# A change to a kernel

A Trainium2 kernel in raw Bass. Each change is traced through the code before it is run; then its result is given, and at the end why.

## The inputs

From the reference program:

~~~python
kernel_name = 'mk_seq_postln_d1_jaxref_r8_a663a2'
~~~

The reference program's inputs, by name, type and shape:

~~~text
L0_attn_x: float32 [1, 2048, 256]
L0_attn_Wq: float32 [256, 256]
L0_attn_Wkv_down: float32 [256, 64]
L0_attn_Wk_up: float32 [64, 256]
L0_attn_Wv_up: float32 [64, 256]
L0_ffn_gate_w: float32 [16, 256]
L0_ffn_w1: float32 [16, 176, 256]
L0_ffn_w2: float32 [16, 256, 176]
L0_ffn_w3: float32 [16, 176, 256]
L0_ffn_sw1: float32 [352, 256]
L0_ffn_sw2: float32 [256, 352]
L0_ffn_sw3: float32 [352, 256]
~~~

## The kernel

This version passes the check below. Parts that the changes do not touch are left out, as marked.

~~~python
from contextlib import ExitStack
from itertools import product
import numpy as np
import concourse.bass as bass
from concourse import mybir
F32 = mybir.dt.float32
F32R = mybir.dt.float32r
BF16 = mybir.dt.bfloat16
I32 = mybir.dt.int32
U32 = mybir.dt.uint32
ALU = mybir.AluOpType
ACT = mybir.ActivationFunctionType
AX = mybir.AxisListType
P = 128
HEADS, DH, LATENT = 16, 16, 64
NOPE = DH // 4
# ... lines 17 to 19 left out
CH = 512
TPC = CH // P
GH = 4
UNITS_PER_CHUNK = HEADS // GH
# ... lines 24 to 27 left out
PARTS = ((0, 0), (0, 1), (1, 0))
# ... lines 29 to 34 left out
TURN_BANKS = 4
LAST_MAX_BANKS = TURN_BANKS - 2
RAW_BUFS = 2
INTER = 176
EXPERTS = 16
TOP_K = 2
HALF = INTER // 2
SHARED_INTER = 2 * INTER
GROUPS = (128, 128, 96)
RING = 4
PROB_BUFS = 3
def build_program(nc, t, out):
    S, E = t["x"].shape
    NCH = S // CH
    TT = S // P
    EARLY = TT - TPC
    SLOTS = (S * TOP_K + EXPERTS * (P - 1)) // P
    NG = len(GROUPS)
    SHARED = NCH * NG
    UNITS = NCH * UNITS_PER_CHUNK
    KT = E // P
    SCALE = 1.0 / float(np.sqrt(DH))
    steps = [(u, b) for u in range(UNITS) for b in range(TPC * (u // UNITS_PER_CHUNK + 1))]
    first_step = {}
    for s, (u, b) in enumerate(steps):
        first_step.setdefault(u, s)
    first_step[UNITS] = len(steps)
# ... lines 62 to 76 left out
    NS = len(steps)
# ... lines 78 to 85 left out
    at = NS
    for u in reversed(range(UNITS)):
        at = min(at, first_step[u] - MAX_AHEAD)
        for bank in reversed(max_banks(u)):
# ... lines 90 to 95 left out
    at = NS
    for c in reversed(range(NCH)):
        for job in reversed(projection_jobs(c)):
# ... lines 99 to 106 left out
        after = last_bank_at[u] + 1 if last_bank_at[u] >= 0 else -1
# ... lines 108 to 126 left out
    LAST_C = NCH - 1
    FREE_AT = next(s for s in aux_at if ("rope", LAST_C, 7) in aux_at[s]) + 3
    TURN_AT = first_step[UNITS - 1] - 2
    UP_EACH = 5
    UP_LOAD_AT = tuple(FREE_AT + UP_EACH * q for q in range(4))
# ... lines 132 to 139 stand in the diff
        aux_at[TURN_AT + EARLY // 2 + c].append(("logit", c, 0))
        aux_at[TURN_AT + EARLY // 2 + c + 1].insert(0, ("turned", c, 0))
    CHOOSE_AT = TURN_AT + EARLY // 2 + LAST_C
# ... lines 143 to 157 left out
    for job in prologue:
# ... lines 159 to 169 left out
    for n, turn in enumerate(turns):
        bank = n % TURN_BANKS if n < first_alone else LAST_MAX_BANKS + n % 2
# ... lines 172 to 175 left out
    TOKEN, BEST, WEIGHTS, ROW = E, E + 1, E + 2, E + 4
# ... lines 177 to 179 left out
    with ExitStack() as ctx:
        def sb(name, shape, dt=F32):
            return ctx.enter_context(nc.sbuf_tensor(name, shape, dt))
        def ps(name, shape):
            return ctx.enter_context(nc.psum_tensor(name, shape, F32))
        def sem(name):
            return ctx.enter_context(nc.semaphore(name))
# ... lines 187 to 198 stand in the diff
        v_ones = lay("v_ones", late, 30720, [P, TT, HEADS, DH + 1])
        w_split = lay("w_split", early, 0, [P, 2, 2048], F32R)
        x_raw = lay("x_raw", early, 4096, [P, KT, CH])
# ... lines 202 to 204 left out
        by_cos = lay("by_cos", early, 9216, [P, 256])
        by_sin = lay("by_sin", early, 9472, [P, 256])
        roped = lay("roped", early, 9728, [P, 2, 256])
# ... lines 208 to 215 stand in the diff
        gate_raw = lay("gate_raw", early, 12792, [P, KT, EXPERTS])
        gate = lay("gate_sb", early, 12824, [P, 2, KT, EXPERTS], F32R)
        row = lay("row", early, 12888, [P, 4, TT])
        before_b = lay("before_b", early, 12952, [P, P], BF16)
# ... lines 220 to 249 stand in the diff
        mx = sb("mx", [P, 2, GH * TPC, NCH + 1])
        mx_row = sb("mx_row", [P, 2, GH * TPC])
        m_rows = sb("m_rows", [GH * TPC, 2, 2, P], F32R)
# ... lines 253 to 281 left out
        gate_ps = [banks_ps[:, 0], banks_ps[:, 1]]
        up_ps = [banks_ps[:, 2], banks_ps[:, 3]]
        y_ps = [banks_ps[:, 4], banks_ps[:, 7]]
        xt_ps = [banks_ps[:, 5], banks_ps[:, 6]]
# ... lines 286 to 306 left out
        pe_scores = sem("pe_scores")
        pe_max = sem("pe_max")
        pe_pv = sem("pe_pv")
        pe_aux = sem("pe_aux")
# ... lines 311 to 328 left out
        shared_loaded = sem("shared_loaded")
        experts_loaded = sem("experts_loaded")
# ... lines 331 to 333 left out
        pe_gate = sem("pe_gate")
        pe_up = sem("pe_up")
        pe_shared = sem("pe_shared")
        wide_silu_done = sem("wide_silu_done")
        wide_hidden_done = sem("wide_hidden_done")
        hidden_low = sem("hidden_low")
        shared_taken = sem("shared_taken")
        x1t_high = sem("x1t_high")
        x1t_low = sem("x1t_low")
        weights_high = sem("weights_high")
        weights_low = sem("weights_low")
        hidden_high = sem("hidden_high")
# ... lines 346 to 351 stand in the diff
        slots_ready = sem("slots_ready")
        experts_ready = sem("experts_ready")
        scattered = sem("scattered")
        xg_loaded = [sem(f"xg_loaded{r}") for r in range(RING)]
        ys_stored = [sem(f"ys_stored{r}") for r in range(RING)]
        pe_xt = sem("pe_xt")
        xt_copied = sem("xt_copied")
        pe_gu = sem("pe_gu")
# ... lines 360 to 365 left out
        results_loaded = [[sem(f"results_loaded{r}_{k}") for k in range(TOP_K)] for r in range(2)]
# ... lines 367 to 370 left out
        sums_ready = sem("sums_ready")
# ... lines 372 to 374 left out
        rows_stored = sem("rows_stored")
# ... lines 376 to 383 left out
        def pairs_of(j, j0, back=0):
# ... lines 385 to 390 left out
        def over_slots(eng, body, end):
            for j in range(LEAD):
                body(j, j % RING, j)
            with eng.Fori(0, TURNS) as turn:
                for k in range(UNROLL):
# ... lines 396 to 401 stand in the diff
            for b in range(TT // TPC):
                if b >= 2:
                    eng.wait_ge(sums_ready, 2 * (b - 1))
# ... lines 405 to 435 left out
        def _(sp):
# ... lines 437 to 461 left out
            def store_piece(c, n):
# ... lines 463 to 465 left out
                for two in range(2):
                    rows = slice(two * (P // 2), (two + 1) * (P // 2))
# ... lines 468 to 470 left out
                if is_q:
                    sp.wait_ge(kq_stored[0], 16 * 6 * (piece // 2 + 1))
                    if piece > 1:
                        sp.wait_ge(k_stacked, 16 * (piece // 2))
                    sp.dma_start(k_stack[0:STACK, 4 * m:4 * m + 4, c * CH:(c + 1) * CH].bitcast(F32),
                                 kq_dram[c, n - 1].rearrange("two copy (d j) n -> (two copy d) j n", j=GH)).then_inc(k_stacked, 16)
                    sp.wait_ge(kq_stored[1], 16 * 6 * (piece // 2 + 1))
            def load_up(q):
                if q:
                    sp.wait_ge(weights_low, q + 1)
                sp.dma_start(up_raw, t["s_up"][:, q // 2, q % 2, :]).then_inc(shared_loaded, 16)
            def clear_slots(i):
                j = i * RING
                n = min(RING, SLOTS - j)
                if i == 0:
                    sp.wait_ge(zeros_ready, 3)
                sp.dma_start(slot_x[j * P:(j + n) * P].rearrange("(i p) n -> p i n", p=P), blank[:, 0:n]).then_inc(slots_cleared, 16)
            def load_rows(c):
# ... lines 489 to 496 stand in the diff
            for s in range(-1, END):
                for job in aux_at.get(s, ()):
# ... lines 499 to 510 left out
                if FREE_AT <= s < NS:
                    sp.wait_ge(pe_scores, GH * s)
                if s in UP_LOAD_AT:
                    load_up(UP_LOAD_AT.index(s))
                if s in CLEAR_AT:
                    clear_slots(CLEAR_AT.index(s))
                if s in ROWS_AT:
# ... lines 518 to 536 stand in the diff
                    sp.wait_ge(pe_xt, j + (1 - RING))
                    sp.wait_ge(routed, pairs_of(j, j0, RING))
                sp.dma_start(xg[:, r, :], slot_x[bass.ds(j * P, P), :]).then_inc(xg_loaded[r], 16)
            over_slots(sp, load, SLOTS)
            load_results(sp, 0)
# ... lines 542 to 548 stand in the diff
            chain = [0]
            def link(ins):
                chain[0] += 1
                ins.then_inc(pool_chain, 1)
                pool.wait_ge(pool_chain, chain[0])
            def split(hi, lo, src, done):
                link(nc.gpsimd.tensor_scalar(hi, src, 1.0, 0.0, ALU.mult, ALU.add))
                nc.gpsimd.tensor_tensor(lo, src, hi.bitcast(F32), ALU.subtract).then_inc(done, 1)
            def split_x(c):
                pool.wait_ge(x_loaded, 16 * (c + 1))
                pool.wait_ge(pe_aux, aux_no[("rope", c - 1, 7)])
# ... lines 560 to 623 left out
            pool.wait_ge(ones_ready, 16 * (NCH - 1))
# ... lines 625 to 638 left out
                    blank_slots()
            def scatter(x, i0, tiles_of):
                for i in tiles_of:
                    for k in range(TOP_K):
                        pool.indirect_dma_start(out=slot_x, out_offset=bass.IndirectOffsetOnAxis(ap=slot[:, k, i0 + i:i0 + i + 1], axis=0),
                                                in_=x[:, i, :], in_offset=None).then_inc(scattered, 16)
            pool.wait_ge(slots_ready, 1)
            pool.wait_ge(slots_cleared, 16 * ((SLOTS + RING - 1) // RING))
            for c in range(LAST_C):
                pool.wait_ge(x1_loaded[c], 16)
            scatter(x1[0], 0, range(1))
            inverse_deviation(LAST_C)
# ... lines 651 to 653 left out
            def store(j, r, j0):
# ... lines 655 to 657 left out
                pool.indirect_dma_start(out=token_y, out_offset=bass.IndirectOffsetOnAxis(ap=dest[:, j0 % (2 * RING):j0 % (2 * RING) + 1], axis=0),
                                        in_=ys[:, r, :], in_offset=None).then_inc(ys_stored[r], 16)
# ... lines 660 to 667 left out
        def _(act):
# ... lines 669 to 721 left out
            for s in range(NS):
# ... lines 723 to 725 left out
                for h in range(GH):
# ... lines 727 to 738 left out
                    if h == 3 and s == FREE_AT:
                        act.dma_start(gate_raw, t["gate"]).then_inc(small_loaded, 16)
                        act.dma_start(consts, t["consts"]).then_inc(small_loaded, 16)
                    if h == 3 and s == FREE_AT + 8:
                        act.wait_ge(small_loaded, 32)
                        nc.scalar.activation(gate[:, 0], gate_raw, ACT.Copy).then_inc(weights_high, 1)
                    if h == 3 and s in UP_SPLIT_AT:
                        q = UP_SPLIT_AT.index(s)
# ... lines 747 to 752 stand in the diff
                    act.wait_ge(hidden_done, n - 1)
                nc.scalar.activation(silu[:, par], gate_ps[par][:, 0:INTER], ACT.Silu).then_inc(silu_done, 1)
            def shared_item(n):
                b, g = divmod(n, NG)
# ... lines 757 to 774 stand in the diff
                    exp_gates(1)
            def slot_tile(j, r, j0):
# ... lines 777 to 783 stand in the diff
            over_slots(act, slot_tile, SLOTS)
            gate_of(SLOTS - 1, (SLOTS - 1) % 2, SLOTS - 1)
            load_results(act, 1)
# ... lines 787 to 793 stand in the diff
        def _(pe):
            def bank_free(turn):
                before = turn_before[turn]
                if before in max_no:
                    pe.wait_ge(max_done, max_no[before])
                elif before:
                    wait_read(pe, before)
                return bank_of(turn)
            def projection(job):
# ... lines 803 to 815 left out
                elif kind == "rope":
# ... lines 817 to 838 left out
                    last.then_inc(pe_aux, 1)
                else:
                    aux = bank_free(job)
                    for i in range(2):
                        tok = slice((2 * n + i) * P, (2 * n + i + 1) * P)
                        for a in range(2):
# ... lines 845 to 853 stand in the diff
                for i in range(TPC):
                    last = nc.tensor.transpose(bank[:, i * EXPERTS:(i + 1) * EXPERTS], logits_t[:, i * P:(i + 1) * P],
                                               ident[0:EXPERTS, 0:EXPERTS])
# ... lines 857 to 865 left out
            def run_aux(job):
                if job[0] == "x1t":
# ... lines 868 to 874 left out
                    last.then_inc(pe_aux, 1)
                elif job[0] == "logit":
# ... lines 877 to 883 stand in the diff
                elif job[0] == "ranks":
                    pe.wait_ge(consts2_ready, 2)
                    pe.wait_ge(members_ready, 1)
                    rank_matmuls(bank_free(job), 0, EARLY).then_inc(pe_aux, 1)
                elif job[0] == "maxima":
                    pe.wait_ge(mx_ready, job[1] + 1)
                    aux = bank_free(job)
                    nc.tensor.transpose(aux[0:GH * TPC, 0:P], mx_row[:, job[1] % 2, :], ident[:]).then_inc(pe_aux, 1)
                elif job[0] == "out":
# ... lines 893 to 896 left out
                    last.then_inc(pe_aux, 1)
                else:
                    projection(job)
            def max_bank(bank):
# ... lines 901 to 904 left out
                own = kb == c
# ... lines 906 to 973 left out
            for s in range(NS + 1):
                banks, jobs = quarters(max_at[s]), quarters(aux_at[s], 2)
                for half in range(2):
# ... lines 977 to 980 left out
                    for job in jobs[half]:
                        run_aux(job)
# ... lines 983 to 1005 stand in the diff
            def turn_hidden(n, par, n0):
                pe.wait_ge(hidden_done, n + 1)
# ... lines 1008 to 1013 left out
            def down(n, par, n0, e):
# ... lines 1015 to 1017 left out
                elif n0 == 0:
                    pe.wait_ge(shared_taken, 2 * NCH)
# ... lines 1020 to 1023 left out
            def down_shared(n):
                b, g = divmod(n, NG)
                rows = GROUPS[g]
                pe.wait_ge(hidden_low, n + 1)
                if g == 0 and b:
                    pe.wait_ge(shared_taken, 2 * b)
# ... lines 1030 to 1036 stand in the diff
            def turn_last_rows():
                pe.wait_ge(x1_ready, TPC * NCH)
                wait_read(pe, ("out", UNITS - 1))
                for p in range(2):
                    for i in range(2):
                        for k in range(KT):
                            last = nc.tensor.transpose(xt_ps[p][:, (2 * i + k) * P:(2 * i + k + 1) * P],
                                                       x1[1][:, 2 * p + i, k * P:(k + 1) * P], ident[:])
# ... lines 1045 to 1051 stand in the diff
            def last_ranks():
                pe.wait_ge(members_ready, 2)
                rank_matmuls(xt_ps[0], EARLY + 1, TPC).then_inc(pe_late, 1)
            pe.wait_ge(weights_low, 5)
            for n in range(SHARED):
# ... lines 1057 to 1063 left out
                if n == 1:
                    pe.wait_ge(weights_low, 6)
                if n >= 1:
                    down_shared(n - 1)
                if n == 6:
                    last_ranks()
# ... lines 1070 to 1076 stand in the diff
            def expert_of(j):
                return pe.value_load(expert[0:1, bass.ds(j, 1)], min_val=0, max_val=EXPERTS - 1)
# ... lines 1079 to 1095 stand in the diff
                    turn_hidden(j - 1, (j0 + 1) % 2, j0 - 1)
                if j0 >= 2:
                    down(j - 2, j0 % 2, j0 - 2, bass.ds(before, 1))
# ... lines 1099 to 1103 left out
        def _(dve):
            chain = [0]
            def link(ins):
                chain[0] += 1
                ins.then_inc(dve_chain, 1)
                dve.wait_ge(dve_chain, chain[0])
# ... lines 1110 to 1137 left out
            def fold_maxima(u):
                c = u // UNITS_PER_CHUNK
                dve.wait_ge(max_done, max_no[max_banks(u)[-1]])
                if u >= 2:
                    dve.wait_ge(pe_aux, aux_no[("maxima", u - 2)])
                nc.vector.tensor_reduce(mx_row[:, u % 2, :], mx[:, u % 2, :, 0:c + 2], AX.X, ALU.max)\
                  .then_inc(mx_ready, 1)
            def read_aux(job):
                dve.wait_ge(pe_aux, aux_no[job])
                kind = job[0]
                aux = bank_of(job)
                if kind == "latent":
                    if job[1]:
                        dve.wait_ge(pe_aux, aux_no[("rope", job[1] - 1, 5)])
                        dve.wait_ge(dve_read, by_dve[("latent", job[1] - 1, 0)])
                    link(nc.vector.tensor_copy(latent_hi[LATENT:P], aux[LATENT:P]))
                    link(nc.vector.tensor_copy(latent[0:LATENT], aux[0:LATENT]))
                    nc.vector.tensor_tensor(latent[LATENT:P], aux[LATENT:P], latent_hi[LATENT:P].bitcast(F32),
# ... lines 1156 to 1165 stand in the diff
                elif kind == "logit":
                    nc.vector.tensor_copy(logits_t, aux[0:EXPERTS]).then_inc(dve_read, 1)
                elif kind == "turned":
# ... lines 1169 to 1171 left out
                elif kind == "ranks":
                    r = aux[:, 0:(EARLY + 1) * EXPERTS].rearrange("p (i e) -> p i e", e=EXPERTS)
                    link(nc.vector.tensor_copy(tiles[:, 0, :], r[:, EARLY, :]))
                    nc.vector.tensor_copy(place[:, 0:EARLY], r[:, 0:EARLY, :]).then_inc(dve_read, 1)
# ... lines 1176 to 1214 left out
            def row_variance():
                nc.vector.tensor_scalar(var_eps[:], mean_var[:, :, 1], EPS, None, ALU.add).then_inc(var_ready, 1)
            def norm_rows(c, i):
# ... lines 1218 to 1220 left out
                nc.vector.tensor_scalar(to, summed[:, i, :], mean_var[:, i, 0:1],
                                        rstd[:, i:i + 1], ALU.subtract, ALU.mult).then_inc(x1_ready, 1)
            def low_gate():
                dve.wait_ge(weights_high, 1)
                nc.vector.tensor_tensor(gate[:, 1], gate_raw, gate[:, 0].bitcast(F32), ALU.subtract).then_inc(weights_low, 1)
            def low_up(q):
# ... lines 1227 to 1236 stand in the diff
                        row_stats(i) if k else add_rows(norm_at[s - i], i)
                if s - NORM_POW in norm_at and k in (0, 2):
                    row_variance() if k else row_moments()
# ... lines 1240 to 1302 left out
            def write_slots(late):
# ... lines 1304 to 1307 left out
                rows = x1[late]
# ... lines 1309 to 1343 left out
            def experts_of():
# ... lines 1345 to 1351 left out
                nc.vector.tensor_scalar(expert[:], expert_f[:, 0, :], float(EXPERTS - 1), None, ALU.min).then_inc(experts_ready, 1)
            def low_last_rows():
# ... lines 1354 to 1362 stand in the diff
                nc.vector.tensor_copy(logits_t, xt_ps[0][0:EXPERTS]).then_inc(late_copied, 1)
            def last_softmax():
                dve.wait_ge(pe_late, 4)
# ... lines 1366 to 1375 left out
            for s in range(NS + 1):
# ... lines 1377 to 1390 left out
                if s in UP_SPLIT_AT:
                    low_up(UP_SPLIT_AT.index(s))
# ... lines 1393 to 1400 stand in the diff
                    second_choice(0)
                if s == CHOOSE_AT + 6:
# ... lines 1403 to 1418 left out
            def wide_hide(n):
                rows = GROUPS[n % NG]
                dve.wait_ge(wide_silu_done, n + 1)
# ... lines 1422 to 1445 stand in the diff
                    last_rows()
                if n == 2:
# ... lines 1448 to 1464 left out
            def route(j, n, r, j0):
                at = slice(j0 % (2 * RING), j0 % (2 * RING) + n)
                rows = xg[:, r:r + n]
                for k in range(n):
                    dve.wait_ge(xg_loaded[r + k], loads_of(j + k, j0 + k))
                for k, op in enumerate((ALU.is_equal, ALU.not_equal)):
                    nc.vector.tensor_tensor(which[:, at, k], rows[:, :, BEST], expert_f[:, 0, bass.ds(j, n)], op).then_inc(route_step, 1)
                dve.wait_ge(route_step, 2 * j + 2)
                nc.vector.tensor_tensor(part_w[:, at], which[:, at], rows[:, :, WEIGHTS:ROW], ALU.mult).then_inc(route_step, 2)
                nc.vector.scalar_tensor_tensor(out=dest[:, at], in0=which[:, at, 1], scalar=float(S), in1=rows[:, :, TOKEN],
# ... lines 1475 to 1480 stand in the diff
                dve.wait_ge(pe_y, j + 1)
                dve.wait_ge(routed, pairs_of(j, j0))
                nc.vector.tensor_scalar(ys[:, r, :], y_ps[j0 % 2][:, 0:E], weight[:, j0 % (2 * RING):j0 % (2 * RING) + 1], None, ALU.mult)\
                  .then_inc(y_taken, 1)
# ... lines 1485 to 1490 stand in the diff
                else:
                    take_shared(NCH - 1)
# ... lines 1493 to 1498 left out
            dve.wait_ge(shared_taken, 2 * NCH)
            for b in range(TT // TPC):
# ... lines 1501 to 1510 stand in the diff
                link(last)
                nc.vector.tensor_scalar(var_eps2[:, at], mean_var2[:, at, 1], EPS, None, ALU.add).then_inc(var2_ready, 1)
                nc.vector.tensor_scalar(neg_mean[:, at], mean_var2[:, at, 0], -1.0, None, ALU.mult).then_inc(var2_ready, 1)
def layout(inputs):
    a = {k.removeprefix("L0_"): np.asarray(v) for k, v in inputs.items()}
    x = a["attn_x"][0]
    S = x.shape[0]
    even, odd = list(range(NOPE, DH, 2)), list(range(NOPE + 1, DH, 2))
    own = list(range(NOPE)) + even + odd
# ... lines 1520 to 1532 left out
    s_dn = np.zeros((len(GROUPS) * P, s_up.shape[0]), np.float32)
    s_dn[:SHARED_INTER] = a["ffn_sw2"].T
    up = np.concatenate([w1, w3], axis=1).transpose(0, 2, 1)
# ... lines 1536 to 1557 left out
def kernel(**inputs):
# ... lines 1559 to 1561 left out
    S, E = arrays["x"].shape
# ... lines 1563 to 1569 left out
~~~

## The check

Each version is built for the chip and then run in the instruction-level simulator with its race detector on. The run must end, and the outputs must be finite and agree with the reference within bounds. A version can fail by a data race, a semaphore race, a deadlock, NaN or inf, wrong values, a read of memory that it has not written, or a refusal by the build. The simulator fills memory that was never written with NaN and refuses most reads of bytes that still belong to an earlier tile. The race detector takes semaphore waits and drains, with what follows from them, as order. Queue order serves between TensorE's matmuls and transposes, except in the row-tile case below; on another engine it does not order a compute instruction's write after an earlier compute instruction's read, whatever the distance. It also counts as data races, when nothing orders them, two engines on one PSUM bank and 32-partition quadrant, reads included; two matmuls from different row tiles of one tiling mode into one bank and quadrant; and two Pool instructions in which different Q7 cores both read or both write the same 16 partitions, the cores being counted from each operand's start partition. A wait on an engine's compute instruction covers its earlier compute instructions. Most reads of SBUF or PSUM bytes last written under another tensor's name are refused, padding included.

## Change 1, to the kernel above

~~~diff
--- before.py
+++ after.py
@@ -132,8 +132,11 @@
     UP_SPLIT_AT = tuple(FREE_AT + 12 + UP_EACH * q for q in range(4))
     CLEAR_AT = tuple(FREE_AT + 9 + 2 * i for i in range((SLOTS + RING - 1) // RING))
     ROWS_AT = tuple(FREE_AT + 34 + 2 * c for c in range(LAST_C))
-    EXPERT_UP_AT = tuple(first_step[UNITS - 3] + 1 + 3 * e for e in range(5)) + \
-        tuple(first_step[UNITS - 2] + 1 + 2 * e for e in range(6)) + tuple(first_step[UNITS - 1] + 1 + 2 * e for e in range(5))
+    SPLIT_ORDER = (0, 1, 12, 2, 3, 4, 13, 5, 6, 7, 14, 15, 8, 9, 10, 11)
+    ALONE = 7
+    EXPERT_UP_AT = tuple(first_step[UNITS - 3] + 3 + 5 * n for n in range(3)) + \
+        tuple(first_step[UNITS - 2] + 1 + 4 * n for n in range(4)) + tuple(first_step[UNITS - 1] + 1 + 3 * n for n in range(5))
+    ALONE_AT = tuple(first_step[UNITS - 1] + 4 + n for n in range(ALONE))
     for p in range(EARLY // 2):
         aux_at[TURN_AT + p].append(("x1t", p, 0))
     for c in range(LAST_C):
@@ -187,12 +190,12 @@
         early = (nc.sbuf_base + 31) // 32 * 32
         sb("early", [P, 13312])
         late = early + 4 * 13312
-        sb("late", [P, 35072])
-        w_raw = sb("w_raw", [P, 2048])
+        sb("late", [P, 37120])
         def words(of, at, n):
             return of[:, at:at + n]
         def lay(name, region, at, shape, dt=F32):
             return nc.alloc_sbuf_tensor_at(name, shape, dt, offset=region + 4 * at)[:]
+        w_raw = lay("w_raw", late, 35072, [P, 2048])
         k_stack = lay("k_stack", late, 0, [ROWS, HEADS // 2, S], F32R)
         q_stack = lay("q_stack", late, 16384, [ROWS, 4, GH, CH], F32R)
         probs = lay("probs", late, 24576, [P, PROB_BUFS, GH, CH])
@@ -208,8 +211,9 @@
         kq_stage = lay("kq_stage", early, 10240, [P, 2, 2, CH], F32R)
         latent = lay("latent", early, 12288, [P, CH], F32R)
         latent_hi = lay("latent_hi", early, 12800, [P, CH], F32R)
-        x1_t = [lay("x1t_first", early, 0, [P, 2, KT, LAST_C * CH], F32R), lay("x1t_last", late, 22032, [P, 2, KT, CH], F32R)]
-        x1 = [lay("x1_first", early, 6144, [P, EARLY, ROW]), lay("x1_last", late, 20992, [P, TPC, ROW])]
+        x1_t = [lay(f"x1t{c}", early, 2048 * c, [P, 2, KT, CH], F32R) for c in range(LAST_C)]
+        x1_t.append(lay("x1t_last", early, 0, [P, 2, KT, CH], F32R))
+        x1 = [lay("x1_first", early, 6144, [P, EARLY, ROW]), lay("x1_last", late, 22528, [P, TPC, ROW])]
         shared_up = lay("shared_up", early, 9264, [P, 2, KT, 2, SHARED_INTER], F32R)
         up_raw = lay("up_raw", early, 12080, [P, SHARED_INTER])
         consts = lay("consts", early, 12432, [P, 356])
@@ -220,30 +224,29 @@
         ones_b = lay("ones_b", early, 13016, [P, P], BF16)
         tiles = lay("tiles", early, 13080, [P, 12, EXPERTS])
         blank = lay("blank", early, 0, [P, RING, ROW])
-        yg = lay("yg", early, 0, [P, 2, TOP_K, TPC, E])
-        ys = lay("ys", early, 4096, [P, RING, E])
-        hidden = lay("hidden", early, 5120, [P, 2, INTER])
-        hidden_t = lay("hidden_t", early, 5472, [HALF, 2, 2, P])
-        stats2 = lay("stats2", early, 5984, [P, TT, 6])
-        mean_var2 = lay("mean_var2", early, 6080, [P, TT, 2])
-        w_up = lay("w_up_sb", late, 0, [P, EXPERTS, KT, 2 * INTER])
-        w_dn = lay("w_dn_sb", late, 11264, [HALF, EXPERTS, 2, E])
-        shared_dn = lay("shared_dn", late, 19456, [P, 2, NG, E], F32R)
-        dn_raw = lay("dn_raw", late, 20992, [P, NG, E])
-        x_tok_last = lay("x_tok_last", late, 20992, [P, TPC, E])
-        wide_silu = lay("wide_silu", late, 24576, [P, 2, CH])
-        wide_hidden = lay("wide_hidden", late, 25600, [P, 2, CH])
-        hidden_split = lay("hidden_split", late, 26624, [P, 2, 2, CH], F32R)
-        xg = lay("xg", late, 28672, [P, RING, ROW])
-        xg_t = lay("xg_t", late, 29712, [P, 2, KT, P])
-        silu = lay("silu", late, 30224, [P, 2, INTER])
-        base = lay("base", late, 30720, [P, TT, E])
-        var_eps2, rstd2, neg_mean, shift = (lay(name, late, 34816 + TT * n, [P, TT])
+        xg = lay("xg", early, 2048, [P, RING, ROW])
+        xg_t = lay("xg_t", early, 3088, [P, 2, 2, KT, P], F32R)
+        silu = lay("silu", early, 4112, [P, 2, INTER])
+        hidden = lay("hidden", early, 4464, [P, 2, INTER])
+        hidden_t = lay("hidden_t", early, 4816, [HALF, 2, 2, P])
+        ys = lay("ys", early, 0, [P, RING, E])
+        stats2 = lay("stats2", early, 1024, [P, TT, 6])
+        mean_var2 = lay("mean_var2", early, 1120, [P, TT, 2])
+        w_up_raw = lay("w_up_raw", late, 0, [P, EXPERTS, 2, KT, 2 * INTER])
+        w_up = lay("w_up_split", late, 0, [P, EXPERTS, 2, KT, 2 * INTER], F32R)
+        w_dn = lay("w_dn_sb", late, 28928, [HALF, EXPERTS, 2, E])
+        yg = lay("yg", late, 0, [P, 2, TOP_K, TPC, E])
+        x_tok_last = lay("x_tok_last", late, 22528, [P, TPC, E])
+        dn_raw = lay("dn_raw", late, 23568, [P, NG, E])
+        shared_dn = [lay("dn_high", late, 24576, [P, NG, E], F32R), lay("dn_low", late, 23568, [P, NG, E], F32R)]
+        wide = lay("wide", late, 25344, [P, 2, CH])
+        hidden_split = lay("hidden_split", late, 26368, [P, 2, 2, CH], F32R)
+        var_eps2, rstd2, neg_mean, shift = (lay(name, late, 24336 + TT * n, [P, TT])
                                             for n, name in enumerate(("var_eps2", "rstd2", "neg_mean", "shift")))
-        part_w = lay("part_w", late, 34880, [P, 2 * RING, TOP_K])
-        which = lay("which", late, 34896, [P, 2 * RING, TOP_K])
-        weight = lay("weight", late, 34912, [P, 2 * RING])
-        dest = lay("dest", late, 34920, [P, 2 * RING], I32)
+        part_w = lay("part_w", late, 24400, [P, 2 * RING, TOP_K])
+        which = lay("which", late, 24416, [P, 2 * RING, TOP_K])
+        weight = lay("weight", late, 24432, [P, 2 * RING])
+        dest = lay("dest", late, 24440, [P, 2 * RING], I32)
         ident = sb("ident", [P, P])
         ident_b = sb("ident_b", [P, P], BF16)
         mask_b = sb("mask_b", [P, P], BF16)
@@ -346,6 +349,10 @@
         pe_late = sem("pe_late")
         late_copied = sem("late_copied")
         tokens_loaded = sem("tokens_loaded")
+        up_loaded = [sem(f"up_loaded{n}") for n in range(EXPERTS)]
+        up_high = sem("up_high")
+        up_low = sem("up_low")
+        xt_low = sem("xt_low")
         shift_ready = sem("shift_ready")
         exps_ready = sem("exps_ready")
         members_ready = sem("members_ready")
@@ -396,6 +403,8 @@
                     body(turn * UNROLL + (LEAD + k), (LEAD + k) % RING, LEAD + k)
             for j in range(LOOP_END, end):
                 body(j, j % RING, j)
+        def sum_of(b):
+            return x1[1][:, :, 0:E] if b == LAST_C else x1[0][:, b * TPC:(b + 1) * TPC, 0:E]
         def load_results(eng, k):
             for r in range(RING):
                 eng.wait_ge(ys_stored[r], 16 * ((SLOTS - 1 - r) // RING + 1))
@@ -489,8 +498,9 @@
                 sp.wait_ge(x1_stored, 16 * (c + 1))
                 sp.dma_start(x1[0][:, c * TPC:(c + 1) * TPC, 0:E],
                              x1_dram[c * CH:(c + 1) * CH].rearrange("(p i) n -> p i n", p=P)).then_inc(x1_loaded[c], 16)
-            def load_expert_up(e):
-                sp.dma_start(w_up[:, e], t["w_up"][:, e]).then_inc(experts_loaded, 16)
+            def load_expert_up(n):
+                e = SPLIT_ORDER[n]
+                sp.dma_start(w_up_raw[:, e, 0], t["w_up"][:, e]).then_inc(up_loaded[n], 16)
             def load_expert_down(e0, e1):
                 sp.dma_start(w_dn[:, e0:e1], t["w_dn"][:, e0:e1]).then_inc(experts_loaded, 16)
             load_chunk(1)
@@ -518,19 +528,15 @@
                     load_rows(ROWS_AT.index(s))
                 if s in EXPERT_UP_AT:
                     load_expert_up(EXPERT_UP_AT.index(s))
-                if s == first_step[UNITS - 2] + 10:
-                    load_expert_down(10, 13)
-                if s == first_step[UNITS - 2] + 12:
-                    load_expert_down(13, EXPERTS)
-                if s == first_step[UNITS - 1]:
-                    sp.dma_start(dn_raw, t["s_dn"]).then_inc(shared_loaded, 16)
-                if s == first_step[UNITS - 1] + 11:
-                    load_expert_down(0, 2)
-            sp.wait_ge(weights_low, 6)
+            sp.wait_ge(pe_scores, GH * NS)
+            sp.dma_start(dn_raw, t["s_dn"]).then_inc(shared_loaded, 16)
             sp.dma_start(x_tok[LAST_C], t["x"][LAST_C * CH:, :].rearrange("(i p) n -> p i n", p=P)).then_inc(tokens_loaded, 16)
-            sp.wait_ge(pe_scores, GH * NS)
-            load_expert_down(2, 6)
-            load_expert_down(6, 10)
+            for n in range(4):
+                sp.wait_ge(pe_gate, 2 * n + 1)
+                load_expert_up(EXPERTS - 4 + n)
+                load_expert_down(3 * n, 3 * n + 3)
+            sp.wait_ge(experts_ready, 1)
+            load_expert_down(12, EXPERTS)
             sp.wait_ge(scattered, 16 * TOP_K * TT)
             def load(j, r, j0):
                 if j0 >= RING:
@@ -542,7 +548,7 @@
             for b in range(TT // TPC):
                 sp.wait_ge(rows_ready, b + 1)
                 sp.dma_start(out[b * CH:(b + 1) * CH].rearrange("(i p) n -> p i n", p=P),
-                             base[:, b * TPC:(b + 1) * TPC]).then_inc(rows_stored, 16)
+                             sum_of(b)).then_inc(rows_stored, 16)
             sp.wait_ge(rows_stored, 16 * (TT // TPC))
         @block.gpsimd
         def _(pool):
@@ -747,6 +753,8 @@
                         act.wait_ge(shared_loaded, 16 * (q + 1))
                         nc.scalar.activation(shared_up[:, 0, q // 2, q % 2, :], up_raw, ACT.Copy).then_inc(weights_high, 1)
             copy_output(UNITS - 1)
+            act.wait_ge(shared_loaded, 16 * 5)
+            nc.scalar.activation(shared_dn[0], dn_raw, ACT.Copy).then_inc(weights_high, 1)
             def gate_of(n, par, n0):
                 act.wait_ge(pe_gu, n + 1)
                 if n0 >= 2:
@@ -757,18 +765,23 @@
                 rows = GROUPS[g]
                 act.wait_ge(pe_gate, n + 1)
                 if n >= 2:
-                    act.wait_ge(wide_hidden_done, n - 1)
-                nc.scalar.activation(wide_silu[0:rows, n % 2], gate_ps[n % 2][0:rows], ACT.Silu).then_inc(wide_silu_done, 1)
+                    act.wait_ge(hidden_low, n - 1)
+                nc.scalar.activation(wide[0:rows, n % 2], gate_ps[n % 2][0:rows], ACT.Silu).then_inc(wide_silu_done, 1)
                 act.wait_ge(wide_hidden_done, n + 1)
                 if n >= 2:
                     act.wait_ge(pe_shared, n - 1)
-                nc.scalar.activation(hidden_split[0:rows, n % 2, 0], wide_hidden[0:rows, n % 2], ACT.Copy).then_inc(hidden_high, 1)
+                nc.scalar.activation(hidden_split[0:rows, n % 2, 0], wide[0:rows, n % 2], ACT.Copy).then_inc(hidden_high, 1)
             for n in range(SHARED):
                 shared_item(n)
+                if ALONE + n < EXPERTS:
+                    e = SPLIT_ORDER[ALONE + n]
+                    act.wait_ge(up_loaded[ALONE + n], 16)
+                    act.wait_ge(up_high, ALONE + n)
+                    nc.scalar.activation(w_up[:, e, 1], w_up_raw[:, e, 0], ACT.Copy).then_inc(up_high, 1)
                 if n == 2:
                     for p in range(2):
                         act.wait_ge(pe_late, p + 1)
-                        nc.scalar.activation(x1_t[1][:, 0, :, 2 * p * P:2 * (p + 1) * P].rearrange("p k (i n) -> p k i n", i=2),
+                        nc.scalar.activation(x1_t[LAST_C][:, 0, :, 2 * p * P:2 * (p + 1) * P].rearrange("p k (i n) -> p k i n", i=2),
                                              xt_ps[p].rearrange("p (i k n) -> p k i n", i=2, k=KT), ACT.Copy)\
                           .then_inc(x1t_high, 1)
                 if n == 4:
@@ -777,7 +790,7 @@
                 act.wait_ge(pe_xt, j + 1)
                 if j0 >= 2:
                     act.wait_ge(pe_gu, j - 1)
-                nc.scalar.activation(xg_t[:, j0 % 2], xt_ps[j0 % 2][:, 0:E].rearrange("p (k n) -> p k n", k=KT), ACT.Copy)\
+                nc.scalar.activation(xg_t[:, j0 % 2, 0], xt_ps[j0 % 2][:, 0:E].rearrange("p (k n) -> p k n", k=KT), ACT.Copy)\
                   .then_inc(xt_copied, 1)
                 if j0:
                     gate_of(j - 1, (j0 + 1) % 2, j0 - 1)
@@ -787,7 +800,7 @@
             for b in range(TT // TPC):
                 act.wait_ge(shift2_ready, b + 1)
                 for i in range(b * TPC, (b + 1) * TPC):
-                    last = nc.scalar.activation(base[:, i, :], base[:, i, :], ACT.Identity, bias=shift[:, i:i + 1],
+                    last = nc.scalar.activation(sum_of(b)[:, i % TPC, :], sum_of(b)[:, i % TPC, :], ACT.Identity, bias=shift[:, i:i + 1],
                                                 scale=rstd2[:, i:i + 1])
                 last.then_inc(rows_ready, 1)
         @block.tensor
@@ -845,9 +858,9 @@
                             last = nc.tensor.matmul(aux[:, 256 * i:256 * i + 256], latent[:, tok], wv[:, a, :],
                                                     start=(a == 0), stop=(a == 1))
                     last.then_inc(pe_aux, 1)
-            def logit_matmuls(bank, x_of, tok):
+            def logit_matmuls(bank, x_of):
                 for n, (k, (a, g)) in enumerate(product(range(KT), PARTS)):
-                    last = nc.tensor.matmul(bank[0:EXPERTS], gate[:, g, k, :], x_of[:, a, k, tok],
+                    last = nc.tensor.matmul(bank[0:EXPERTS], gate[:, g, k, :], x_of[:, a, k, :],
                                             start=(n == 0), stop=(n == 3 * KT - 1))
                 return last
             def turn_logits(bank):
@@ -877,7 +890,7 @@
                     c = job[1]
                     pe.wait_ge(weights_low, 1)
                     wait_read(pe, ("x1t", 2 * c + 1, 0))
-                    logit_matmuls(bank_free(job), x1_t[0], slice(c * CH, (c + 1) * CH)).then_inc(pe_aux, 1)
+                    logit_matmuls(bank_free(job), x1_t[c]).then_inc(pe_aux, 1)
                 elif job[0] == "turned":
                     wait_read(pe, ("logit", job[1], 0))
                     turn_logits(bank_free(job)).then_inc(pe_aux, 1)
@@ -983,23 +996,22 @@
                     if half and s % 2 == 0 and 2 <= s <= NS:
                         values(s - 2)
                         values(s - 1)
-            def up(n, par, n0, x_of, e):
+            def up(n, par, n0, e):
                 if n0 >= 2:
                     pe.wait_ge(hidden_done, n - 1)
-                for k in range(KT):
-                    last = nc.tensor.matmul(gate_ps[par][:, 0:2 * INTER], x_of(k), w_up[:, e, k, :],
-                                            start=(k == 0), stop=(k == KT - 1))
+                for m, (k, (a, w)) in enumerate(product(range(KT), PARTS)):
+                    last = nc.tensor.matmul(gate_ps[par][:, 0:2 * INTER], xg_t[:, par, a, k, :], w_up[:, e, 1 - w, k, :],
+                                            start=(m == 0), stop=(m == 3 * KT - 1))
                 last.then_inc(pe_gu, 1)
             def up_shared(n):
                 b, g = divmod(n, NG)
                 rows, at = GROUPS[g], g * P
-                x_of, tok = (x1_t[1], slice(0, CH)) if b == LAST_C else (x1_t[0], slice(b * CH, (b + 1) * CH))
                 if n >= 2:
                     pe.wait_ge(wide_hidden_done, n - 1)
                 for half, bank, done in ((0, gate_ps, pe_gate), (1, up_ps, pe_up)):
                     for m, (k, (a, w)) in enumerate(product(range(KT), PARTS)):
                         last = nc.tensor.matmul(bank[n % 2][0:rows], shared_up[:, w, k, half, at:at + rows],
-                                                x_of[:, a, k, tok], start=(m == 0), stop=(m == 3 * KT - 1))
+                                                x1_t[b][:, a, k, :], start=(m == 0), stop=(m == 3 * KT - 1))
                     last.then_inc(done, 1)
                     if n == 0 and half == 0:
                         run_aux(("out", UNITS - 1))
@@ -1030,7 +1042,7 @@
                 for i in range(TPC):
                     for m, (a, w) in enumerate(PARTS):
                         last = nc.tensor.matmul(y_ps[i // 2][:, i % 2 * E:(i % 2 + 1) * E],
-                                                hidden_split[0:rows, n % 2, a, i * P:(i + 1) * P], shared_dn[0:rows, w, g, :],
+                                                hidden_split[0:rows, n % 2, a, i * P:(i + 1) * P], shared_dn[w][0:rows, g, :],
                                                 start=(g == 0 and m == 0 and i % 2 == 0), stop=(g == NG - 1 and m == 2),
                                                 skip_group_check=True)
                 last.then_inc(pe_shared, 1)
@@ -1045,7 +1057,7 @@
                     last.then_inc(pe_late, 1)
             def last_logits():
                 pe.wait_ge(x1t_low, 2)
-                logit_matmuls(xt_ps[0], x1_t[1], slice(0, CH)).then_inc(pe_late, 1)
+                logit_matmuls(xt_ps[0], x1_t[LAST_C]).then_inc(pe_late, 1)
             def turn_last_logits():
                 pe.wait_ge(late_copied, 1)
                 turn_logits(xt_ps[1]).then_inc(pe_late, 1)
@@ -1070,7 +1082,7 @@
             def turn_rows(j, r, par, j0):
                 pe.wait_ge(xg_loaded[r], loads_of(j, j0))
                 if j0 >= 2:
-                    pe.wait_ge(xt_copied, j - 1)
+                    pe.wait_ge(xt_low, j - 1)
                 for k in range(KT):
                     last = nc.tensor.transpose(xt_ps[par][:, k * P:(k + 1) * P], xg[:, r, k * P:(k + 1) * P], ident[:])
                 last.then_inc(pe_xt, 1)
@@ -1079,17 +1091,18 @@
             def slot_tile(j, r, j0):
                 if j0 == 0:
                     pe.wait_ge(experts_ready, 1)
-                    pe.wait_ge(experts_loaded, 16 * (EXPERTS + 5))
+                    pe.wait_ge(experts_loaded, 16 * 5)
+                    pe.wait_ge(up_low, EXPERTS)
                     pe.wait_ge(slots_ready, 2)
                     turn_rows(0, 0, 0, 0)
                 own = expert_of(j)
                 before = expert_of(j - 2) if j0 >= 2 else None
                 if j0 + 1 < SLOTS:
                     turn_rows(j + 1, (r + 1) % RING, (j0 + 1) % 2, j0 + 1)
-                pe.wait_ge(xt_copied, j + 1)
+                pe.wait_ge(xt_low, j + 1)
                 if j0 == 0:
                     pe.wait_ge(wide_hidden_done, SHARED)
-                up(j, j0 % 2, j0, lambda k: xg_t[:, j0 % 2, k, :], bass.ds(own, 1))
+                up(j, j0 % 2, j0, bass.ds(own, 1))
                 if j0 == 0:
                     down_shared(SHARED - 1)
                 else:
@@ -1156,10 +1169,10 @@
                                             ALU.subtract).then_inc(dve_read, 1)
                 elif kind == "x1t":
                     p = job[1]
-                    tok = slice(2 * p * P, 2 * (p + 1) * P)
+                    tok = slice(2 * (p % 2) * P, 2 * (p % 2 + 1) * P)
                     if p == 0:
                         dve.wait_ge(slots_cleared, 16 * ((SLOTS + RING - 1) // RING))
-                    hi, lo = (x1_t[0][:, n, :, tok].rearrange("p k (i n) -> p k i n", i=2) for n in range(2))
+                    hi, lo = (x1_t[p // 2][:, n, :, tok].rearrange("p k (i n) -> p k i n", i=2) for n in range(2))
                     src = aux.rearrange("p (i k n) -> p k i n", i=2, k=KT)
                     link(nc.vector.tensor_copy(hi, src))
                     nc.vector.tensor_tensor(lo, src, hi.bitcast(F32), ALU.subtract).then_inc(dve_read, 1)
@@ -1227,10 +1240,16 @@
                 dve.wait_ge(weights_high, q + 2)
                 nc.vector.tensor_tensor(shared_up[:, 1, q // 2, q % 2, :], up_raw, shared_up[:, 0, q // 2, q % 2, :].bitcast(F32),
                                         ALU.subtract).then_inc(weights_low, 1)
-            def split_down():
-                dve.wait_ge(shared_loaded, 16 * 5)
-                link(nc.vector.tensor_copy(shared_dn[:, 0], dn_raw))
-                nc.vector.tensor_tensor(shared_dn[:, 1], dn_raw, shared_dn[:, 0].bitcast(F32), ALU.subtract).then_inc(weights_low, 1)
+            def low_down():
+                dve.wait_ge(weights_high, 6)
+                nc.vector.tensor_tensor(shared_dn[1], dn_raw, shared_dn[0].bitcast(F32), ALU.subtract).then_inc(weights_low, 1)
+            def low_expert(n):
+                e = SPLIT_ORDER[n]
+                if n < ALONE:
+                    dve.wait_ge(up_loaded[n], 16)
+                    nc.vector.tensor_copy(w_up[:, e, 1], w_up_raw[:, e, 0]).then_inc(up_high, 1)
+                dve.wait_ge(up_high, n + 1)
+                nc.vector.tensor_tensor(w_up[:, e, 0], w_up_raw[:, e, 0], w_up[:, e, 1].bitcast(F32), ALU.subtract).then_inc(up_low, 1)
             def norm_part(s, k):
                 for i in range(TPC):
                     if s - i in norm_at and k in (0, 2):
@@ -1354,9 +1373,9 @@
                 for p in range(2):
                     tok = slice(2 * p * P, 2 * (p + 1) * P)
                     dve.wait_ge(x1t_high, p + 1)
-                    nc.vector.tensor_tensor(x1_t[1][:, 1, :, tok].rearrange("p k (i n) -> p k i n", i=2),
+                    nc.vector.tensor_tensor(x1_t[LAST_C][:, 1, :, tok].rearrange("p k (i n) -> p k i n", i=2),
                                             xt_ps[p].rearrange("p (i k n) -> p k i n", i=2, k=KT),
-                                            x1_t[1][:, 0, :, tok].bitcast(F32).rearrange("p k (i n) -> p k i n", i=2),
+                                            x1_t[LAST_C][:, 0, :, tok].bitcast(F32).rearrange("p k (i n) -> p k i n", i=2),
                                             ALU.subtract).then_inc(x1t_low, 1)
             def copy_last_logits():
                 dve.wait_ge(pe_late, 3)
@@ -1393,8 +1412,8 @@
                 if s == CHOOSE_AT:
                     wait_read(dve, ("turned", LAST_C - 1, 0))
                     softmax(0)
-                if s == CHOOSE_AT + 1:
-                    split_down()
+                if s in ALONE_AT:
+                    low_expert(ALONE_AT.index(s))
                 if s == CHOOSE_AT + 2:
                     scale_probs(0)
                     first_choice(0)
@@ -1422,24 +1441,27 @@
                 dve.wait_ge(pe_up, n + 1)
                 if n >= 2:
                     dve.wait_ge(hidden_high, n - 1)
-                nc.vector.tensor_tensor(wide_hidden[0:rows, n % 2], wide_silu[0:rows, n % 2], up_ps[n % 2][0:rows], ALU.mult)\
+                nc.vector.tensor_tensor(wide[0:rows, n % 2], wide[0:rows, n % 2], up_ps[n % 2][0:rows], ALU.mult)\
                   .then_inc(wide_hidden_done, 1)
             def split_hidden(n):
                 rows = GROUPS[n % NG]
                 dve.wait_ge(hidden_high, n + 1)
-                nc.vector.tensor_tensor(hidden_split[0:rows, n % 2, 1], wide_hidden[0:rows, n % 2],
+                nc.vector.tensor_tensor(hidden_split[0:rows, n % 2, 1], wide[0:rows, n % 2],
                                         hidden_split[0:rows, n % 2, 0].bitcast(F32), ALU.subtract).then_inc(hidden_low, 1)
             def take_shared(b):
                 dve.wait_ge(pe_shared, NG * (b + 1))
-                x, i0 = (x1[1], 0) if b == LAST_C else (x1[0], b * TPC)
+                dve.wait_ge(scattered, 16 * TOP_K * TPC * (b + 1))
                 for two in range(2):
-                    nc.vector.tensor_tensor(base[:, b * TPC + 2 * two:b * TPC + 2 * two + 2, :], x[:, i0 + 2 * two:i0 + 2 * two + 2, 0:E],
-                                            y_ps[two].rearrange("p (i n) -> p i n", i=2), ALU.add).then_inc(shared_taken, 1)
+                    rows = sum_of(b)[:, 2 * two:2 * two + 2]
+                    nc.vector.tensor_tensor(rows, rows, y_ps[two].rearrange("p (i n) -> p i n", i=2), ALU.add).then_inc(shared_taken, 1)
+            low_down()
             for n in range(SHARED):
                 wide_hide(n)
                 if n == 3:
                     room_left()
                 split_hidden(n)
+                if ALONE + n < EXPERTS:
+                    low_expert(ALONE + n)
                 if n == 0:
                     last_moments()
                 if n == 1:
@@ -1475,6 +1497,10 @@
                                                op0=ALU.mult, op1=ALU.add).then_inc(routed, 2)
                 dve.wait_ge(route_step, 2 * j + 4)
                 nc.vector.tensor_tensor(weight[:, at], part_w[:, at, 0], part_w[:, at, 1], ALU.add).then_inc(routed, 2)
+            def low_rows(j, par):
+                dve.wait_ge(xt_copied, j + 1)
+                nc.vector.tensor_tensor(xg_t[:, par, 1], xt_ps[par][:, 0:E].rearrange("p (k n) -> p k n", k=KT),
+                                        xg_t[:, par, 0].bitcast(F32), ALU.subtract).then_inc(xt_low, 1)
             def take(j, r, j0):
                 if j0 >= RING:
                     dve.wait_ge(ys_stored[r], loads_of(j, j0) - 16)
@@ -1485,6 +1511,10 @@
             def slot_tile(j, r, j0):
                 if j0 % 2 == 0:
                     route(j, min(2, SLOTS - j0), r, j0)
+                if j0 == 0:
+                    low_rows(0, 0)
+                if j0 + 1 < SLOTS:
+                    low_rows(j + 1, (j0 + 1) % 2)
                 hide(j, j0 % 2, j0)
                 if j0:
                     copy_hidden(j - 1, (j0 + 1) % 2, j0 - 1)
@@ -1501,10 +1531,10 @@
                 at = slice(b * TPC, (b + 1) * TPC)
                 for k in range(TOP_K):
                     dve.wait_ge(results_loaded[b % 2][k], 16 * (b // 2 + 1))
-                    nc.vector.tensor_tensor(base[:, at, :], base[:, at, :], yg[:, b % 2, k], ALU.add).then_inc(sums_ready, 1)
+                    nc.vector.tensor_tensor(sum_of(b), sum_of(b), yg[:, b % 2, k], ALU.add).then_inc(sums_ready, 1)
                     dve.wait_ge(sums_ready, 2 * b + k + 1)
                 for i in range(b * TPC, (b + 1) * TPC):
-                    last = nc.vector.bn_stats(stats2[:, i, :], base[:, i, :])
+                    last = nc.vector.bn_stats(stats2[:, i, :], sum_of(b)[:, i % TPC, :])
                 link(last)
                 for i in range(b * TPC, (b + 1) * TPC):
                     last = nc.vector.bn_aggr(mean_var2[:, i, :], stats2[:, i, :])
~~~

### Trace

1. Inventory, in diff order.
   - Schedule: `SPLIT_ORDER`, `ALONE = 7`, new `EXPERT_UP_AT` (3+4+5 loads), `ALONE_AT`.
   - Layout: region `late` grows to 37120 words and takes `w_raw`. `x1_t` becomes four tensors, the last over the first. `xg`, `xg_t`, `silu`, `hidden`, `ys` move in `early`. `w_up` gains a high/low axis, `base` goes, `wide` merges two buffers, and `w_dn`, `yg`, `shared_dn` move.
   - Semaphores: `up_loaded[n]`, `up_high`, `up_low`, `xt_low`.
   - SP: new order of loads. `sum_of(b)` replaces `base`.
   - ACT: splits of `shared_dn` and of nine experts.
   - PE: three-term `up`, waits on `xt_low` and `up_low`.
   - DVE: `low_down`, `low_expert`, `low_rows`, in-place `take_shared` with a wait on `scattered`.

2. Space. The old regions plus `w_raw` are 13312+35072+2048 words and the new ones 13312+37120, the same total. In `late`, `w_up` is 16*1408 = 22528 words. `x1_last` ends at 22528+1040 = 23568, `dn_raw` at 24336, `var_eps2` and its fellows at 24400, `dest` at 24448. `dn_high` is 24576..25344, `wide` ends at 26368, `hidden_split` at 28416, `w_dn` is 28928..37120. No two of these overlap except the intended raw/split pairs.

3. Do early expert loads hit live `k_stack` or `q_stack`? The old loads covered words up to 3520, 7744 and 11264 in the last three units, which fits 4096 words freed per unit. New: experts 0, 1 reach 2816 in UNITS-3; 2, 3, 4 reach 7040 in UNITS-2; 5, 6, 7 reach 11264 in UNITS-1. Expert 12 (16896..18304) and 13 (to 19712) lie in q slots 0 and 1. Experts 14 and 15 (19712..22528) reach q slot 2, where the old `dn_raw` was loaded at the same unit. The exact unit mapping is in left-out lines, but the printed old loads agree. SP waits `pe_scores, GH * s` first.

4. Expert split. DVE at UNITS-1 +4..+10 handles n = 0..6 after `up_loaded[n]`, and ACT handles n = 7..15 in shared items 0..8. `act.wait_ge(up_high, ALONE + n)` makes ACT's first increment follow DVE's seventh. DVE waits `up_high, n + 1` before overwriting `w_up_raw` in place. High is index 1 and low is 0; `up` reads `1 - w`, so w=0 picks high. All 16 are covered, and `pe.wait_ge(up_low, EXPERTS)` closes it.

5. Late SP loads. Waits `pe_gate` 1, 3, 5, 7 precede experts 8..11 and `w_dn` 0..11. ACT needs load 12 at item 5 and load 15 at item 8; each has been enabled by then. The five down loads give 80, matching `16 * 5`. `w_dn` 0..11 lands on probs slot 2 and `v_ones` after PE's last `values`, which `pe_gate` covers in PE order; 12..15 land on `w_raw` after `experts_ready`.

6. `shared_dn`. The fifth `shared_loaded` gives 80, ACT raises `weights_high` to 6, `low_down` raises `weights_low` to 6, and PE waits 6 at n == 1. The removed SP wait on `weights_low, 6` guarded `dn_raw` against `x_tok_last`; these no longer overlap (23568 against an end of 23552). That removal is sound.

7. `wide`. ACT's silu n waits `hidden_low, n - 1`. For n=2 that is DVE's split 0, which itself waited for ACT's high copy, so both readers of the slot are done. DVE's in-place product waits `wide_silu_done`.

8. `x1t_last` over `x1t0`. ACT writes it after `shared_item(2)`, whose `wide_hidden_done` 3 implies `pe_up` 3, the last read of chunk 0. DVE's low half waits `x1t_high`. `xg` over `x1t1` (2048..3088) is loaded after SP's `pe_gate` 7, and items 3..5 are finished by then.

9. Slot loop. PE in tile j transposes row j+1 after `xt_low` j, ACT copies, DVE subtracts, and `up(j)` waits `xt_low` j+1. DVE runs `low_rows(j+1)` before `hide(j)`. ACT's copy of j+1 needs `pe_gu` j besides PE's transpose of that row, and PE needs `hidden_done` j-1. For j=0, 1 and a middle j no cycle appears. `xg_t` reuse is ordered by ACT's `pe_gu, j - 1` through `xt_copied`.

10. `yg` over experts 0..2: results load after every `ys_stored` count, which follows PE's last use of `w_up`.

11. In-place `take_shared`. It writes `rows = sum_of(b)[...]`, inside `x1`, which Pool's scatters read as DMA source `in_=x[:, i, :]`. Formerly it wrote `base` and no such order was needed. The guard is `dve.wait_ge(scattered, 16 * TOP_K * TPC * (b + 1))`: 128, 256, 384, 512. Does 128 mean that the first eight scatters are done?

12. Every scatter uses one `scattered` semaphore, +16 each, 32 DMAs in all. Inside `scatter` nothing waits between issues, so tiles of chunks 0, 1 and 2 can be in flight together. The Trainium skill's DMA page says SWDGE posts +1 from each of 16 engines, which finish independently, and that with two DMAs in flight on one semaphore a threshold can pass before the earlier DMA has landed. Thus 128 can be composed partly of +1s from the ninth and later scatters while one of the first eight still reads `x1[0]`. The same applies to 256.

13. Does a line restrict this? `scatter(x1[0], 0, range(1))` issues two, then `inverse_deviation(LAST_C)`. The remaining scatters are in left-out lines 651 to 653, too few for a visible completion wait per chunk, though these cannot be read. The threshold 512 is the total and is sound. 384 is the early total, sound if the last rows' scatters start later, after the early ones have landed. The old reader, SP's `scattered, 16 * TOP_K * TT`, used only the total. Elsewhere, DMAs that overlap and need partial counts have one semaphore each: `x1_loaded[c]`, `up_loaded[n]`, `ys_stored[r]`.

14. Progress of that wait: Pool needs `inverse_deviation`, fed by DVE at n = 0, before it issues chunk 0's other tiles; `take_shared(0)` comes after `pe_shared` 3. No deadlock shows.

15. Weighing. Space, naming, values and progress close on printed lines. The open fault is the partial wait on `scattered` at 128 and 256, which different increments can meet. It is met at `take_shared(0)`. The forecast is a semaphore race, with the overwrite of `x1` under a scatter's read as its data side. The doubt lies in the left-out issue lines and in whether DMAs of one Pool queue are taken as completing in order.

Verdict before the run: it fails with a semaphore race (chance of passing: 36 in 100).

### Result

The version failed with a semaphore race.

~~~text
SemaphoreRace: DVE (I-11511) waits for semaphore $187 scattered >= 128, which can be met by Pool (I-1147) (incremented it to 16), Pool (I-1150) (incremented it to 32), Pool (I-1155) (incremented it to 48), Pool (I-1158) (incremented it to 64), Pool (I-1161) (incremented it to 80), Pool (I-1164) (incremented it to 96), Pool (I-1167) (incremented it to 112), Pool (I-1170) (incremented it to 128) and also by Pool (I-1197) (incremented it to 272), Pool (I-1200) (incremented it to 288), Pool (I-1203) (incremented it to 304), Pool (I-1206) (incremented it to 320), Pool (I-1209) (incremented it to 336), Pool (I-1212) (incremented it to 352), Pool (I-1215) (incremented it to 368), Pool (I-1218) (incremented it to 384): on hardware the wait may pass after either.
~~~

## Trying a fix

Steps 11 to 13 found it: DVE's `dve.wait_ge(scattered, 16 * TOP_K * TPC * (b + 1))` at 128 counts the scatters up to I-1170, but those from I-1197 (272 to 384) can fill it too. Pool must hold each chunk's scatters until the earlier chunks have landed; this cures 256 and 384 as well.

~~~diff
--- before.py
+++ after.py
@@ -646,4 +646,6 @@
             def scatter(x, i0, tiles_of):
                 for i in tiles_of:
+                    if i0 + i and (i0 + i) % TPC == 0:
+                        pool.wait_ge(scattered, 16 * TOP_K * (i0 + i))
                     for k in range(TOP_K):
                         pool.indirect_dma_start(out=slot_x, out_offset=bass.IndirectOffsetOnAxis(ap=slot[:, k, i0 + i:i0 + i + 1], axis=0),
~~~

Pool's new waits stand at 128, 256 and 384, before the first scatter of chunks 1, 2 and 3. Each counts every scatter issued so far, so later increments follow the ones that DVE counts. Only DMA completions feed these waits, which makes a new deadlock unlikely; the total of 512 and the semaphores stay as they were. The counts assume that the left-out calls go through `scatter` in ascending tile order, likely from the message. A hidden second fault is the main risk. Chance of passing: 74 in 100.

The patched version passed the check.

The pass confirms that holding each chunk's scatters closes the race; the patched version was not run on a chip. The patch cures it with more order than needed: the overlap of scatters from different chunks is given up. "Pool must hold" is too strong, since one semaphore per chunk would separate the counts without those waits. The ascending tile order rested on left-out calls. No other printed place shows the slip.

## Why change 1 failed

The deciding rule is that a partial count has to be filled by the same increments every time: those it leaves out have to come after the wait, or after the ones it counts. It comes from the Trainium skill's DMA page and the check's semaphore rule.

In the passing kernel the sum went to `base`, so the scatters' source stayed intact, and SP alone among the printed lines waited, for the total.

A chip could be harmed: DVE may overwrite rows that an early scatter still reads.

The trace in hindsight. The forecast was right. Steps 11 and 12 decided it. The result confirms the doubt at 128; the claim in step 12 that the same applies to 256 was not reported by this run, though the same arithmetic supports it.

Step 13 rested on left-out issue lines, as did its condition "sound if the last rows' scatters start later" for 384. Step 3's unit mapping also rested on left-out lines. On the second part of step 15's doubt, the failing version's message shows that the checker does not take all the DMAs of the Pool queue as completing in order.

To carry over. When a wait is for a partial count, as here before an in-place write to a buffer that DMAs read, check that each increment it leaves out is ordered after the wait or after the increments it counts. A wait for the full total does not show that a partial one is safe.
